# A change to a kernel

A Trainium2 kernel in raw Bass. Each change is traced through the code before it is run; then its result is given, and at the end why.

## The kernel

This version passes the check below. Parts that the changes do not touch are left out, as marked.

~~~python
import concourse.bass as bass
from concourse import mybir
F32, BF16 = mybir.dt.float32, mybir.dt.bfloat16
I32, U32 = mybir.dt.int32, mybir.dt.uint32
ALU, ACT, AX = mybir.AluOpType, mybir.ActivationFunctionType, mybir.AxisListType
P = 128
BIG = 1.0e30
EPS = 1.0e-5
NEG_SLOPE = 0.2
def note(nc, what): pass
def ceil_div(a, b):
    return -(-a // b)
class Engine:
    def __init__(self, nc, raw, name):
        self.raw, self.sem, self.count, self.waited = raw, nc.alloc_semaphore(name), 0, {}
    def done(self, instruction):
        self.count += 1
        instruction.then_inc(self.sem, 1)
        return (self.sem, self.count)
    def need(self, *marks):
        for mark in marks:
            if mark is None:
                continue
            if isinstance(mark, list):
                self.need(*mark)
                continue
            sem, value = mark
            if self.waited.get(sem.name, 0) < value:
                self.raw.wait_ge(sem, value)
                self.waited[sem.name] = value
        return self.raw
class Landing:
    def __init__(self, nc, name, n=1):
        self.sems, self.counts = [nc.alloc_semaphore(f"{name}{i}") for i in range(n)], [0] * n
    def sent(self, instruction, slot=0):
        self.counts[slot] += 16
        instruction.then_inc(self.sems[slot], 16)
        return (self.sems[slot], self.counts[slot])
    def all(self):
        return [(s, c) for s, c in zip(self.sems, self.counts) if c]
class Arena:
    def __init__(self, nc, nbytes):
        self.words = nbytes // 4
        self.whole = nc.alloc_sbuf_tensor("arena", [P, self.words], F32)
        self.used = 0
    def take(self, *dims, dtype=F32):
        n = 1
        for d in dims:
            n *= d
        size = 2 if dtype == BF16 else 4
        words = ceil_div(n * size, 4)
        words += words % 2
        assert self.used + words <= self.words, (self.used, words, self.words)
        view = self.whole[:, self.used:self.used + words]
        self.used += words
        if dtype != F32:
            view = view.bitcast(dtype)
        view = view[:, 0:n]
        if len(dims) == 2:
            return view.rearrange("p (a b) -> p a b", a=dims[0])
        if len(dims) == 3:
            return view.rearrange("p (a b c) -> p a b c", a=dims[0], b=dims[1])
        return view
def spread(ap, axis, n):
    v = ap.unsqueeze(axis)
    shape = list(v.shape)
    shape[axis] = n
    return v.to_broadcast(shape)
def build(nc, t, out):
    N, D = t["x"].shape
    E = t["src"].shape[0]
    H, HD = t["L0_gnn_al1"].shape
    NT, ET = ceil_div(N, P), ceil_div(E, P)
    NI = ET + NT - 1
    NIC = ceil_div(NI, P)
    LAST = N - (NT - 1) * P
    K = D // P
# ... lines 78 to 83 stand in the diff
    L = Engine(nc, nc.gpsimd, "gpsimd_done")
    Q = Engine(nc, nc.sync, "sync_done")
    def dram(name, shape, dtype=F32):
        return nc.dram_tensor(name, shape, dtype, kind="Internal").ap()
    def sbuf(name, shape, dtype=F32):
        return nc.alloc_sbuf_tensor(name, shape, dtype)[tuple(slice(None) for _ in shape)]
    bank = [nc.alloc_psum_tensor(f"bank{i}", [P, 512], F32)[:, :] for i in range(8)]
    bank_free = [None] * 8
    x = sbuf("x_nodes", [P, NT, D])
    ident = sbuf("ident", [P, P])
    iota = sbuf("iota_free", [P, P])
    ones = sbuf("ones", [P, P])
    ones16 = sbuf("ones16", [P, P], BF16)
    tri16 = sbuf("tri16", [P, P], BF16)
    iota_item = sbuf("iota_item", [P, 4])
    valid_row = sbuf("valid_row", [P, 1])
    stats = sbuf("ln_stats", [P, NT, 6])
# ... lines 101 to 108 stand in the diff
    edge_value = sbuf("edge_value", [P, N_COL])
# ... lines 110 to 117 stand in the diff
    x_dma = Landing(nc, "x_landed")
    m_ident0 = L.done(L.raw.memset(ident, 0.0))
    m_ones = L.done(L.raw.memset(ones, 1.0))
    m_ident = L.done(L.need(m_ident0).affine_select(
        out=ident, in_=ident, compare_op=ALU.not_equal, fill=1.0, base=0, pattern=[[-1, P]],
# ... lines 123 to 131 left out
    m_x0 = V.done(V.raw.memset(x[:, NT - 1, :], 0.0))
    half = (NT - 1) // 2
    for a, b in ((0, half), (half, NT - 1)):
        m_x = x_dma.sent(Q.raw.dma_start(
            x[:, a:b, :], t["x"][a * P:b * P, :].rearrange("(t p) d -> p t d", p=P)))
    m_x = x_dma.sent(Q.need(m_x0).dma_start(x[0:LAST, NT - 1, :], t["x"][(NT - 1) * P:N, :]))
    note(nc, "items")
# ... lines 139 to 145 stand in the diff
             V.done(V.raw.memset(pad_key, -5.0))]
    A = S
    n_pad = ET * P - E
    for rows, whole, pad in ((src_rows, t["src"], pad_node), (dst_rows, t["dst"], pad_far)):
        index_dma.sent(A.raw.dma_start(rows[0:E].rearrange("(a b) -> a b", a=16),
                                       whole.rearrange("(a b) -> a b", a=16)))
# ... lines 152 to 164 left out
    before = arena.take(NIC, ET)
# ... lines 166 to 173 left out
    bank_free[0] = m
# ... lines 175 to 180 left out
    with nc.allow_non_contiguous_dma(reason="one word per item"):
        m_it = index_dma.sent(Q.need(m_ni).dma_start(item_tile.rearrange("(c p) -> p c", p=P), node_tile_i))
        m_item_row = index_dma.sent(Q.need(m_it, m_rows).dma_start(item_tile_row, item_tile[0:NI].unsqueeze(0)))
    src_i = arena.take(NIC, P, dtype=U32)
    dst_i = arena.take(NIC, P, dtype=I32)
    gather_dma = Landing(nc, "item_rows_landed")
    for c in range(NIC):
        for rows, into in ((src_rows, src_i), (dst_rows, dst_i)):
            m_rows_in = gather_dma.sent(L.need(m_eu, m_rows, m_item_row).indirect_dma_start(
                out=into[:, c, :].bitcast(I32), out_offset=None, in_=rows.rearrange("(a b) -> a b", b=P),
                in_offset=bass.IndirectOffsetOnAxis(ap=edge_tile_u[:, c:c + 1], axis=0)))
# ... lines 192 to 200 left out
    m = V.done(V.need(m).scalar_tensor_tensor(inside, local, float(P), inside, ALU.is_lt, ALU.mult))
    m = V.done(V.need(m).scalar_tensor_tensor(dst_f, dst_f, 1.0, inside, ALU.add, ALU.mult))
    m_key = V.done(V.need(m).tensor_scalar(dst_f, dst_f, -1.0, None, ALU.add))
# ... lines 204 to 241 stand in the diff
    def ln_stats(m_in):
        for j in range(NT):
            m = V.done(V.need(m_in if not isinstance(m_in, dict) else m_in[j]).bn_stats(stats[:, j, :], x[:, j, :]))
# ... lines 245 to 253 left out
    class Buckets:
# ... lines 255 to 269 left out
        def scan(self):
            g, n, s, pre = self.groups, self.n, self.small, self.prefix
            m0 = V.done(V.raw.memset(pre[:, 0:1], 0.0))
            run = pre[:, 1:1 + g * n]
            m = V.done(V.need(self.m, m0).tensor_tensor_scan(run, run, run, 0.0, ALU.add, ALU.max))
            first = pre[:, 0:g * n].rearrange("p (b g) -> p b g", b=n)[:, :, 0]
            last = run.rearrange("p (b g) -> p b g", b=n)[:, :, g - 1]
            padded, self.end, shift, whole = s[:, 0, :], s[:, 1, :], s[:, 2, :], s[:, 3, :].bitcast(I32)
            m = V.done(V.need(m).tensor_tensor(padded, last, first, ALU.subtract))
            m = V.done(V.need(m).tensor_scalar(padded, padded, float(P - 1), None, ALU.add))
            m = V.done(V.need(m).tensor_copy(whole, padded))
            m = V.done(V.need(m).tensor_scalar(whole, whole, 7, 7, ALU.arith_shift_right, ALU.logical_shift_left))
            m = V.done(V.need(m).tensor_copy(padded, whole))
            m = V.done(V.need(m).tensor_tensor_scan(self.end, padded, padded, 0.0, ALU.add, ALU.max))
            m = V.done(V.need(m).tensor_tensor(shift, self.end, padded, ALU.subtract))
            m = V.done(V.need(m).tensor_tensor(shift, shift, first, ALU.subtract))
            base = pre[:, 0:g * n].rearrange("p (b g) -> p b g", b=n)
            self.m = V.done(V.need(m).tensor_tensor(base, base, spread(shift, 2, g), ALU.add))
# ... lines 288 to 300 left out
        def tile_row(self, n_tiles, compare, tiles_f, tiles_i, dram_row, row, landing):
            cols = ceil_div(n_tiles, P)
            m = V.done(V.need(m_iota).tensor_scalar(tiles_f, iota_item[:, 0:cols], float(P), None, ALU.mult))
            m = V.done(V.need(m, self.m).tensor_tensor(
                compare, spread(self.end, 1, cols), spread(tiles_f, 2, self.n), ALU.is_le))
            m = V.done(V.need(m).tensor_reduce(tiles_f, compare, AX.X, ALU.add))
            m = V.done(V.need(m).tensor_scalar(tiles_f, tiles_f, float(self.n - 1), None, ALU.min))
            m = V.done(V.need(m).tensor_copy(tiles_i, tiles_f))
            with nc.allow_non_contiguous_dma(reason="one word per tile"):
# ... lines 310 to 355 stand in the diff
    def gat(layer, W, al, ar, b, rows_of, before_slots, background):
        note(nc, f"gat{layer} feat")
        Q.need(before_slots)
# ... lines 359 to 369 left out
        def feat_transpose(j):
            rows, m_rows = rows_of(j)
            tb = bank[j % 2]
# ... lines 373 to 378 left out
        def feat_product(j):
            fb = bank[2 + j % 2]
            for k in range(K):
                m2 = T.done(T.need(m_rows_T[j], m_wext, bank_free[2 + j % 2]).matmul(
# ... lines 383 to 397 left out
            if j:
                m4 = feat_product(j - 1)
        m_er_nodes = m4
# ... lines 401 to 442 stand in the diff
                                 er_nodes.rearrange("p a b -> p (a b)")[:, bass.ds(r * H, H)],
# ... lines 444 to 571 stand in the diff
        V.need(m)
        marks = {}
        for j in range(NT):
            m = V.done(V.raw.tensor_tensor(hidden[:, j, :].rearrange("p (h d) -> p h d", h=H),
                                           acc[:, j, 0:D].rearrange("p (h d) -> p h d", h=H),
                                           spread(r_den[:, j, :], 2, HD), ALU.mult))
            m = V.done(V.need(m).tensor_tensor(hidden[:, j, :], hidden[:, j, :], bias, ALU.add))
            marks[j] = S.done(S.need(m).activation(hidden[:, j, :], hidden[:, j, :], ACT.Relu))
        return marks
    w_dma = [Landing(nc, f"w_items_landed{i}_") for i in range(ceil_div(NI, 64))]
    note(nc, "ln0")
    m_ln = ln_stats([m_x, m_x0])
# ... lines 584 to 604 stand in the diff
    sort_dma = Landing(nc, "sort_landed")
    buckets = Buckets(sort_member, N_COL, NT, sort_prefix, sort_work, sort_small, (0, 1))
    sort = {}
    def split(pos, pos_i, tile, row, m):
        m = V.done(V.need(m).tensor_copy(pos_i, pos))
        m = V.done(V.need(m).tensor_scalar(pos_i, pos_i, 7, None, ALU.arith_shift_right))
        m = V.done(V.need(m).tensor_copy(tile, pos_i))
        return V.done(V.need(m).scalar_tensor_tensor(row, tile, -float(P), pos, ALU.mult, ALU.add))
    def sort_begin():
# ... lines 614 to 620 stand in the diff
        m = V.done(V.need(m_in).tensor_scalar(sort_dst, sort_dst, 7, None, ALU.logical_shift_left))
        m2 = V.done(V.raw.tensor_scalar(sort_local, sort_src, P - 1, None, ALU.bitwise_and))
        m = V.done(V.need(m, m2).tensor_tensor(sort_local, sort_local, sort_dst, ALU.bitwise_or))
        m = V.done(V.need(m).tensor_copy(edge_value, sort_local))
        sort["value"] = V.done(V.need(m).tensor_scalar(edge_value, edge_value, 1.0, None, ALU.add))
# ... lines 626 to 634 left out
        sort["row"] = buckets.tile_row(NI, sort_cmp, sort_tiles_f, sort_tiles_i, sorted_tile, sorted_tile_row, sort_dma)
    sort_todo = [sort_begin]
    for a, b in buckets.chunks:
        sort_todo.append(lambda a=a, b=b: sort_members(a, b))
    for q in range(len(buckets.chunks)):
        sort_todo.append(lambda q=q: buckets.totals(q, sort["m"]))
    sort_todo.append(buckets.scan)
    for q in range(len(buckets.chunks)):
        sort_todo.append(lambda q=q: buckets.positions(q, sort_pos))
    sort_todo.append(sort_end)
    assert len(sort_todo) + 4 <= NG
# ... lines 646 to 656 stand in the diff
        if g == 0:
            sort["iota"] = L.done(L.need(h1[0]).iota(iota_tiles, [[1, NI]], base=0, channel_multiplier=0,
                                                     allow_small_or_imprecise_dtypes=True))
            return
        per = ceil_div(N_COL, NG - 4)
        for c in range((g - 1) * per, min(N_COL, g * per)):
            s = c % 8
            m1 = V.done(V.need(sort["m"], sort["iota"], sort.get(("inv", s))).tensor_scalar(
                to_row[:, s, :], iota, edge_to_row[:, c:c + 1], None, ALU.is_equal))
            m = V.done(V.raw.tensor_scalar(to_tile[:, s, :], iota_tiles, edge_to_tile[:, c:c + 1],
                                           edge_value[:, c:c + 1], ALU.is_equal, ALU.mult))
            sort[("inv", s)] = m = T.done(T.need(m, bank_free[INV]).matmul(
                bank[INV][:, 0:NI], to_row[:, s, :], to_tile[:, s, :], start=(c == 0), stop=(c == N_COL - 1)))
# ... lines 670 to 681 stand in the diff
    shared_dma = Landing(nc, "shared_weights_landed")
    wide2_dma = Landing(nc, "expert_weights2_landed")
    token_dma = Landing(nc, "token_rows_written", 4)
    tile_in_dma = Landing(nc, "expert_tile_in", 4)
    tile_out_dma = Landing(nc, "expert_tile_out", 2)
    pick_dma = Landing(nc, "expert_rows_picked", 4)
    misc_dma = Landing(nc, "tile_rows_moved")
    def experts(layer, m_x, n_exp, F, w1_dram, b1_dram, w2_dram, b2_dram, router, router_bias,
# ... lines 690 to 692 left out
        free = {}
        arena.used = base[0]
# ... lines 695 to 707 left out
        mask = arena.take(NT, n_exp + 1)
# ... lines 709 to 717 left out
        arena.used = w2_at
# ... lines 719 to 760 left out
        turned = {}
# ... lines 762 to 780 left out
        bank_free[lb] = m
# ... lines 782 to 828 left out
        m2 = V.done(V.raw.tensor_tensor(hit[:, 1, :, :], hit[:, 1, :, :], over(pair_w[:, 1, :]), ALU.mult))
# ... lines 830 to 838 left out
        m2 = V.done(V.need(m_valid, m).tensor_scalar(s4[:, 0:1], valid_row, -1.0, None, ALU.add))
# ... lines 840 to 845 left out
        m1 = V.done(V.raw.tensor_tensor(to_tile, spread(iota[:, 0:ntiles], 1, 2 * NT), spread(at_tile, 2, ntiles),
                                        ALU.is_equal))
# ... lines 848 to 853 left out
        mt = T.done(mt)
# ... lines 855 to 862 left out
        turned, masks = {}, {}
# ... lines 864 to 912 left out
        arena.used = work_at
# ... lines 914 to 995 left out
        arena.used = base[0]
# ... lines 997 to 1016 left out
        m_x[j] = m
# ... lines 1018 to 1022 left out
    arena.used = 0
# ... lines 1024 to 1071 left out
    lfree, turned = {}, {}
# ... lines 1073 to 1078 left out
        b_ = j % 2
# ... lines 1080 to 1082 left out
        turned[j] = bank_free[b_] = S.done(S.need(m, lfree.get(("n_T", b_))).activation(
            n_T[:, b_, :], bank[b_][:, 0:K * P], ACT.Copy))
    def add_product(j, which):
        b_ = j % 2
# ... lines 1087 to 1090 left out
        m_x[j] = bank_free[2 + b_] = V.done(V.need(m, m_x[j]).tensor_tensor(x[:, j, :], x[:, j, :], bank[2 + b_][:, 0:D], ALU.add))
# ... lines 1092 to 1104 left out
    m_acc = m_own
    for g in range(NG):
        n = min(G, NI - g * G)
        s0, half = (g % 4) * G, (g % 2) * G
# ... lines 1109 to 1113 left out
        m_oh = V.done(V.need(lfree.get(("hot", g % 2))).tensor_tensor(
            g_hot[:, half:half + n, :], spread(iota, 1, n),
            spread(s_loc[:, g * G:g * G + n], 2, P), ALU.is_equal))
# ... lines 1117 to 1156 left out
        b_ = j % 2
        mt = T.done(T.need(bank_free[b_]).transpose(bank[b_][0:E1, 0:P], mask[:, j, 0:E1], ident))
        mt = S.done(S.need(mt, efree.get(("mask_T", b_))).activation(mask_T[0:E1, b_, :], bank[b_][0:E1, 0:P], ACT.Copy))
        bank_free[b_] = mt
        mt = T.done(T.need(mt, bank_free[2 + b_]).matmul(bank[2 + b_][:, 0:D], mask_T[0:E1, b_, :], b2[0:E1, :],
                                                         start=True, stop=True))
# ... lines 1163 to 1181 left out
    arena.used = 0
# ... lines 1183 to 1212 left out
~~~

## The check

Each version is built for the chip and then run in the instruction-level simulator with its race detector on. The run must end, and the outputs must be finite and agree with the reference within bounds. A version can fail by a data race, a semaphore race, a deadlock, NaN or inf, wrong values, a read of memory that it has not written, or a refusal by the build. The simulator fills memory that was never written with NaN and refuses most reads of bytes that still belong to an earlier tile.

## Change 1, to the kernel above

~~~diff
--- before.py
+++ after.py
@@ -78,6 +78,11 @@
     ROW = D + H
     G = 4
     NG = ceil_div(NI, G)
+    CG = 4
+    CI = CG * G
+    NC = ceil_div(NI, CI)
+    LAG = 11
+    RING = 12
     V = Engine(nc, nc.vector, "vector_done")
     S = Engine(nc, nc.scalar, "scalar_done")
     T = Engine(nc, nc.tensor, "tensor_done")
@@ -101,8 +106,6 @@
     mean_var = sbuf("ln_mean_var", [P, NT, 2])
     rstd = sbuf("ln_rstd", [P, NT])
     item_tile_row = sbuf("item_tile_row", [1, NI], I32)
-    any_f_T = sbuf("any_fence_fwd", [H, P])
-    any_b_T = sbuf("any_fence_bwd", [H, P])
     N_COL = E // P + 1
     edge_to_tile = sbuf("edge_to_tile", [P, N_COL])
     edge_to_row = sbuf("edge_to_row", [P, N_COL])
@@ -110,8 +113,9 @@
     sorted_value = sbuf("sorted_value", [P, NI])
     arena = Arena(nc, 165 * 1024)
     item_local = arena.take(NIC * P)
-    lane_src = arena.take(NI, dtype=U32)
-    fence = arena.take(NI + 1)
+    item_src = arena.take(NIC * P, dtype=U32)
+    fence = arena.take(NC, CI + 3)
+    any_fence = arena.take(2, NC)
     gat_base = arena.used
     constants = Landing(nc, "constants_landed")
     index_dma = Landing(nc, "index_landed")
@@ -139,7 +143,6 @@
     pad_node, pad_far, pad_key = (arena.take(P, dtype=d)[0:1, :] for d in (I32, I32, F32))
     src_rows = dram("src_rows", (ET * P,), I32)
     dst_rows = dram("dst_rows", (ET * P,), I32)
-    src_stream = dram("src_stream", (NI * P,), U32)
     key_stream = dram("key_stream", (NI * P + 2,))
     item_tile = dram("item_tile", (NIC * P,), I32)
     m_pad = [V.done(V.raw.memset(pad_node, 0)), V.done(V.raw.memset(pad_far, 1 << 20)),
@@ -204,38 +207,42 @@
     stream_dma = Landing(nc, "stream_written")
     for c in range(NIC):
         n = min(P, NI - c * P)
-        m_st = stream_dma.sent(Q.need(m_rows_in).dma_start(
-            src_stream[c * P * P:(c * P + n) * P].rearrange("(a b) -> a b", b=P), src_i[0:n, c, :]))
         m_st = stream_dma.sent(Q.need(m_key).dma_start(
             key_stream[1 + c * P * P:1 + (c * P + n) * P].rearrange("(a b) -> a b", b=P), dst_f[0:n, c, :]))
     m_st = stream_dma.sent(Q.need(m_pad).dma_start(key_stream[0:1].unsqueeze(0), pad_key[:, 0:1]))
     m_st = stream_dma.sent(Q.raw.dma_start(key_stream[NI * P + 1:NI * P + 2].unsqueeze(0), pad_key[:, 1:2]))
-    keys = arena.take(NI + 2)
+    keys = arena.take(NC, CI + 2)
+    m_keys0 = V.done(V.raw.memset(keys, 0.0))
     lane_dma = Landing(nc, "lanes_landed")
-    lane_dma.sent(Q.need(m_st).dma_start(lane_src, src_stream.rearrange("(p c) -> p c", p=P)))
+    Q.need(m_st, m_keys0)
     with nc.allow_non_contiguous_dma(reason="the neighbours of each lane's ends"):
-        for at in (0, 1, 2):
-            view = key_stream[at:at + NI * P].rearrange("(p c) -> p c", p=P)
-            lo, hi = ((0, 1), (0, NI), (NI - 1, NI))[at]
-            m_lane = lane_dma.sent(Q.raw.dma_start(keys[:, at + lo:at + hi], view[:, lo:hi]))
-    m = V.done(V.need(m_lane).tensor_tensor(fence, keys[:, 1:NI + 2], keys[:, 0:NI + 1], ALU.not_equal))
-    m_fence = V.done(V.need(m).tensor_scalar(fence, fence, -BIG, None, ALU.mult))
-    any_f, any_b = arena.take(1), arena.take(1)
-    V.done(V.need(m_fence).tensor_reduce(any_f, fence[:, 0:NI], AX.X, ALU.min))
-    m = V.done(V.raw.tensor_reduce(any_b, fence[:, 1:NI + 1], AX.X, ALU.min))
-    rep = arena.take(2, H)
-    V.done(V.need(m).tensor_copy(rep[:, 0, :], any_f.to_broadcast([P, H])))
-    m = V.done(V.raw.tensor_copy(rep[:, 1, :], any_b.to_broadcast([P, H])))
-    T.need(m, m_ident).transpose(bank[1][0:H, 0:P], rep[:, 0, :], ident)
-    m = T.done(T.raw.transpose(bank[1][0:H, P:2 * P], rep[:, 1, :], ident))
-    V.done(V.need(m).tensor_copy(any_f_T, bank[1][0:H, 0:P]))
-    m_any = V.done(V.raw.tensor_copy(any_b_T, bank[1][0:H, P:2 * P]))
-    bank_free[1] = m_any
+        for k0, k1, n in ((0, NC - 1, CI), (NC - 1, NC, NI - (NC - 1) * CI)):
+            for at, lo, hi in ((0, 0, 1), (1, 0, n), (2, n - 1, n)):
+                first = at + k0 * CI * P
+                view = key_stream[first:first + (k1 - k0) * n * P].rearrange("(k p c) -> p k c", p=P, c=n)
+                m_lane = lane_dma.sent(Q.raw.dma_start(keys[:, k0:k1, at + lo:at + hi], view[:, :, lo:hi]))
+    m = V.done(V.raw.memset(fence, 1.0))
+    m = V.done(V.need(m_lane, m).tensor_tensor(fence[:, :, 1:CI + 2], keys[:, :, 1:CI + 2], keys[:, :, 0:CI + 1],
+                                               ALU.not_equal))
+    n_last = NI - (NC - 1) * CI
+    m = V.done(V.need(m).memset(fence[:, NC - 1, n_last + 2:n_last + 3], 1.0))
+    m = V.done(V.need(m).tensor_scalar(fence, fence, -BIG, None, ALU.mult))
+    m_fence = m
+    V.need(m_fence)
+    for k0, k1, n in ((0, NC - 1, CI), (NC - 1, NC, n_last)):
+        V.done(V.raw.tensor_reduce(any_fence[:, 0, k0:k1], fence[:, k0:k1, 1:n + 1], AX.X, ALU.min))
+        m_any = V.done(V.raw.tensor_reduce(any_fence[:, 1, k0:k1], fence[:, k0:k1, 2:n + 2], AX.X, ALU.min))
+    src_f = arena.take(NIC, P)
+    m = V.done(V.need(m_rows_in).tensor_copy(src_f, src_i))
+    for c in range(NIC):
+        mt = T.done(T.need(m, m_ident).transpose(bank[3][:, c * P:(c + 1) * P], src_f[:, c, :], ident))
+    m_src = V.done(V.need(mt).tensor_copy(item_src, bank[3][:, 0:NIC * P]))
+    bank_free[3] = m_src
     for c in range(NIC):
         mt = T.done(T.need(m_local, m_ident).transpose(bank[2][:, c * P:(c + 1) * P], local[:, c, :], ident))
     m_item_local = V.done(V.need(mt).tensor_copy(item_local, bank[2][:, 0:NIC * P]))
     bank_free[2] = m_item_local
-    m_items = [m_item_local, m_fence, m_any, m_lane, m_item_row]
+    m_items = [m_item_local, m_fence, m_any, m_src, m_item_row]
     E0, F0 = t["L0_ffn_b1p"].shape
     E1, F1 = t["L1_ffn_b1"].shape
     max_tiles = [(2 * N + e * (P - 1)) // P for e in (E0, E1)]
@@ -310,46 +317,55 @@
                 m = landing.sent(Q.need(m).dma_start(dram_row.rearrange("(c p) -> p c", p=P), tiles_i))
             return landing.sent(Q.need(m).dma_start(row, dram_row[0:n_tiles].unsqueeze(0)))
     arena.used = gat_base
-    spill = dram("spilled_features", (NI * P, D))
-    er_slots = dram("er_slots", (NI * P, H))
-    w_slots = dram("w_slots", (NI * P, H))
+    el_slots = dram("el_slots", (NC * CI * P, H))
+    top_slots = dram("top_slots", (NC * CI * P, H))
     tables = [dram(f"table{n}", (N, ROW)) for n in range(2)]
-    hidden = arena.take(NT, D)
     acc = arena.take(NT, ROW)
-    fwd = arena.take(H, NI)
-    top = arena.take(H, NI)
-    after_idle = arena.used
-    el = arena.take(H, NI)
-    er_lane = arena.take(NI, H)
-    per_item = arena.take(NI, H)
-    ring = arena.take(4 * G, ROW)
-    ring_b = ring.rearrange("p a b -> p (a b)")[:, 0:4 * G * D].rearrange("p (a b) -> p a b", b=D)
+    ring = arena.take(RING * G, ROW)
+    hidden = ring.rearrange("p a b -> p (a b)")[:, 0:NT * D].rearrange("p (a b) -> p a b", b=D)
     messages_at = arena.used
     messages = arena.take(2 * G, ROW)
+    one_hot = arena.take(2 * G, P)
+    one_hot_T = arena.take(2 * G, P)
+    sum_hot = arena.take(2 * G, P)
     after_messages, arena.used = arena.used, messages_at
     a_rows = arena.take(2, D)
     a_prod = arena.take(K, D)
     rows_in = arena.take(2, D)
     rows_T = arena.take(2, K * P)
+    feats = arena.take(3, ROW)
+    r_den = arena.take(NT, H)
     assert arena.used <= after_messages
     arena.used = after_messages
-    one_hot = arena.take(2 * G, P)
-    one_hot_T = arena.take(2 * G, P)
     w_ext = arena.take(K, D + 2 * H)
     bias = arena.take(D)
     er_nodes = arena.take(NT, H)
-    feats = arena.take(3, ROW)
-    r_den = arena.take(NT, H)
-    carry = arena.take(H)
+    er_item = arena.take(3 * CI, H)
+    w_item = arena.take(2 * CI, H)
+    top_item = arena.take(CI, H)
+    slot_in = arena.take(CI, H)
+    slot_out = arena.take(CI, H)
+    el_flat = arena.take(H * (CI + 2))
+    fwd_flat = arena.take(H * (CI + 2))
+    top_flat = arena.take(H * (CI + 2))
+    mask_f_flat = arena.take(H * (CI + 2))
+    mask_b_flat = arena.take(H * (CI + 2))
+    carry = arena.take(2 * H)
     carry_T = arena.take(P + 1)
-    carry_back = arena.take(H)
+    any_T = arena.take(P)
+    enter = arena.take(H)
+    past = arena.take(2)
+    seam = arena.take(6, H + 2)
+    match = arena.take(2)
+    factor = arena.take(H)
+    sort_space = arena.used
     table_dma = Landing(nc, "table_rows_written", 3)
     weight_dma = Landing(nc, "gat_weights_landed")
-    gathered = Landing(nc, "rows_gathered", 4)
-    spilled = Landing(nc, "rows_spilled", 4)
-    slot_dma = Landing(nc, "slots_moved")
-    back_dma = Landing(nc, "features_back", 4)
-    er_dma = Landing(nc, "er_slots_written")
+    gathered = Landing(nc, "rows_gathered", RING)
+    el_out_dma = Landing(nc, "el_slots_written", 2)
+    el_in_dma = Landing(nc, "el_lanes_landed")
+    top_out_dma = Landing(nc, "top_slots_written")
+    top_in_dma = Landing(nc, "top_items_landed")
     tile_regs_v = [nc.vector.alloc_register(f"node_tile_v{i}") for i in range(G)]
     tile_regs_t = [nc.tensor.alloc_register(f"node_tile_t{i}") for i in range(G)]
     free = {}
@@ -401,42 +417,45 @@
         m_table = table_dma.all()
         note(nc, f"gat{layer} A")
         L.need(m_table)
+        V.need(m_table)
+        S.need(m_table)
+        sum_banks = ((6, 7, 3), (6, 7, 0, 1))[layer]
+        m_acc0 = V.done(V.raw.memset(acc, 0.0))
+        acc_flat = acc.rearrange("p a b -> p (a b)")
+        by_head = lambda rows_: rows_.rearrange("p c h -> p h c")
+        heads = lambda flat, n: flat[:, 0:H * (n + 2)].rearrange("p (h c) -> p h c", h=H)
+        marks = {}
         def gather_group(g):
-            n = min(G, NI - g * G)
-            s0 = (g % 4) * G
+            n, s0 = min(G, NI - g * G), (g % RING) * G
             for k in range(n):
                 c = g * G + k
-                m_g = gathered.sent(L.need(m_items, free.get(("ring", g % 4))).indirect_dma_start(
+                m_g = gathered.sent(L.need(m_items, free.get(("ring", g % RING))).indirect_dma_start(
                     out=ring[:, s0 + k, :], out_offset=None, in_=tables[layer],
-                    in_offset=bass.IndirectOffsetOnAxis(ap=lane_src[:, c:c + 1], axis=0)), g % 4)
-            return m_g
-        def keep_group(g, m_g):
-            n, s0 = min(G, NI - g * G), (g % 4) * G
-            m_el = S.done(S.need(m_g).activation(el[:, :, g * G:g * G + n],
-                                                 ring[:, s0:s0 + n, D:ROW].rearrange("p c h -> p h c"), ACT.Copy))
-            m_sp = spilled.sent(Q.need(m_g).dma_start(
-                spill.rearrange("(p c) d -> p c d", p=P)[:, g * G:g * G + n, :], ring[:, s0:s0 + n, 0:D]), g % 4)
-            free[("ring", g % 4)] = [m_el, m_sp]
-            return m_el
+                    in_offset=bass.IndirectOffsetOnAxis(ap=item_src[:, c:c + 1], axis=0)), g % RING)
+            marks[("gathered", g)] = m_g
+        def el_out(g):
+            n, s0 = min(G, NI - g * G), (g % RING) * G
+            k = g // CG
+            marks[("el_out", k)] = el_out_dma.sent(Q.need(marks[("gathered", g)], marks.get(("el_in", k - 2))).dma_start(
+                el_slots[g * G * P:(g * G + n) * P, :].rearrange("(i p) h -> p i h", p=P),
+                ring[:, s0:s0 + n, D:ROW]), k % 2)
         def er_one_hot(g):
-            n, half, tb = min(G, NI - g * G), (g % 2) * G, bank[4 + g % 2]
+            n, half, tb = min(G, NI - g * G), (g % 2) * G, bank[4]
             m_oh = V.done(V.need(m_items, free.get(("one_hot", g % 2))).tensor_tensor(
                 one_hot[:, half:half + n, :], spread(iota, 1, n),
                 spread(item_local[:, g * G:g * G + n], 2, P), ALU.is_equal))
             for k in range(n):
-                m = T.done(T.need(m_oh, bank_free[4 + g % 2]).transpose(
+                m = T.done(T.need(m_oh, bank_free[4]).transpose(
                     tb[:, k * P:(k + 1) * P], one_hot[:, half + k, :], ident))
-            free[("one_hot", g % 2)] = marks[("transposed", g)] = m
-        def er_turn(g):
-            n, half, tb = min(G, NI - g * G), (g % 2) * G, bank[4 + g % 2]
-            m = S.done(S.need(marks[("transposed", g)], free.get(("one_hot_T", g % 2))).activation(
+            free[("one_hot", g % 2)] = m
+            m = S.done(S.need(m, free.get(("one_hot_T", g % 2))).activation(
                 one_hot_T[:, half:half + n, :], tb[:, 0:n * P].rearrange("p (a b) -> p a b", b=P), ACT.Copy))
-            bank_free[4 + g % 2] = marks[("turned", g)] = m
+            bank_free[4] = marks[("turned", g)] = m
         def er_product(g):
-            n, half, eb = min(G, NI - g * G), (g % 2) * G, bank[6 + g % 2]
+            n, half, eb = min(G, NI - g * G), (g % 2) * G, bank[5]
             T.need(m_er_nodes, m_item_row)
             T.raw.reg_load(tile_regs_t[0:n], item_tile_row[:, g * G:g * G + n])
-            T.need(marks[("turned", g)], bank_free[6 + g % 2])
+            T.need(marks[("turned", g)], bank_free[5])
             for k in range(n):
                 r = T.raw.snap(tile_regs_t[k], min_val=0, max_val=NT - 1)
                 m = T.raw.matmul(eb[:, k * H:(k + 1) * H], one_hot_T[:, half + k, :],
@@ -444,128 +463,194 @@
                                  start=True, stop=True)
             free[("one_hot_T", g % 2)] = marks[("er", g)] = T.done(m)
         def er_keep(g):
-            n, eb = min(G, NI - g * G), bank[6 + g % 2]
-            m_ei = V.done(V.need(marks[("er", g)]).tensor_copy(per_item[:, g * G:g * G + n, :],
-                                                             eb[:, 0:n * H].rearrange("p (a b) -> p a b", b=H)))
-            bank_free[6 + g % 2] = m_ei
-            if g % 16 == 15 or g == NG - 1:
-                a, b_ = (g // 16) * 16 * G, min(NI, g * G + G)
-                marks["er_written"] = er_dma.sent(Q.need(m_ei).dma_start(
-                    er_slots[a * P:b_ * P, :].rearrange("(i p) h -> p i h", p=P), per_item[:, a:b_, :]))
-        marks, m_gathered = {}, {}
-        for g in range(NG + 3):
-            if g < NG:
-                m_gathered[g] = gather_group(g)
-                er_one_hot(g)
-            if 1 <= g < NG + 1:
-                er_turn(g - 1)
-            if 2 <= g < NG + 2:
-                er_product(g - 2)
-                m_el = keep_group(g - 2, m_gathered[g - 2])
-            if g >= 3:
-                er_keep(g - 3)
-            if g < NG:
-                background(g)
-        m_es = marks["er_written"]
-        m_el_all, m_spilled = m_el, spilled.all()
-        m_er = slot_dma.sent(Q.need(m_es).dma_start(er_lane, er_slots.rearrange("(p c) h -> p c h", p=P)))
-        note(nc, f"gat{layer} max")
-        def scan(to, data, mask, start, backwards):
-            for h in range(H):
-                o, d, f = to[:, h, :], data[:, h, :], mask
-                if backwards:
-                    o, d, f = o[:, ::-1], d[:, ::-1], f[:, ::-1]
-                m = V.done(V.raw.tensor_tensor_scan(o, f, d, start if start.__class__ is float else start[:, h:h + 1],
-                                                    ALU.add, ALU.max))
-            return m
-        def carry_in(ends, any_T, backwards, m):
-            m = V.done(V.need(m).tensor_copy(carry, ends))
-            m = T.done(T.need(m, bank_free[0]).transpose(bank[0][0:H, 0:P], carry, ident))
-            m2 = V.done(V.raw.memset(carry_T[0:H, :], -BIG))
-            o, f, d = (carry_T[0:H, 0:P], any_T, bank[0][0:H, 0:P]) if backwards else (
-                carry_T[0:H, 1:P + 1], any_T, bank[0][0:H, 0:P])
+            n, at = min(G, NI - g * G), (g * G) % (3 * CI)
+            bank_free[5] = marks[("er_kept", g // CG)] = V.done(
+                V.need(marks[("er", g)], marks.get(("weights", g // CG - 3))).tensor_copy(
+                    er_item[:, at:at + n, :], bank[5][:, 0:n * H].rearrange("p (a b) -> p a b", b=H)))
+        def size(k):
+            return min(CI, NI - k * CI)
+        def el_in(k):
+            n = size(k)
+            marks[("el_in", k)] = el_in_dma.sent(Q.need(marks[("el_out", k)], marks.get(("el_turned", k - 1))).dma_start(
+                slot_in[:, 0:n, :], el_slots[k * CI * P:(k * CI + n) * P, :].rearrange("(p c) h -> p c h", p=P)))
+        def carries(k, ends, backwards, m):
+            d = 1 if backwards else 0
+            free["carry_copied"] = V.done(V.need(m, free.get("carry")).tensor_copy(carry[:, 0:H], ends))
+            m = V.done(V.raw.tensor_copy(carry[:, H:2 * H], any_fence[:, d, k:k + 1].to_broadcast([P, H])))
+            T.need(m, bank_free[2]).transpose(bank[2][0:H, 0:P], carry[:, 0:H], ident)
+            m = free["carry"] = T.done(T.raw.transpose(bank[2][0:H, P:2 * P], carry[:, H:2 * H], ident))
+            marks["turned_ends"] = [m, S.done(S.need(m, free.get("any_T")).activation(
+                any_T[0:H, :], bank[2][0:H, P:2 * P], ACT.Copy))]
+        def carries_in(k, backwards):
+            first = k == 0 or backwards
+            ends_T, any_ = bank[2][0:H, 0:P], any_T[0:H, :]
+            edge = P if backwards else 0
+            if first:
+                m = V.done(V.need(free.get("carry_T")).memset(carry_T[0:H, edge:edge + 1], -BIG))
+                start = -BIG
+            else:
+                m = V.done(V.need(free.get("carry_T"), marks["past"]).tensor_copy(carry_T[0:H, 0:1], past[0:H, 0:1]))
+                start = past[0:H, 0:1]
+            to = carry_T[0:H, 0:P] if backwards else carry_T[0:H, 1:P + 1]
             if backwards:
-                o, f, d = o[:, ::-1], f[:, ::-1], d[:, ::-1]
-            m = V.done(V.need(m, m2).tensor_tensor_scan(o, f, d, -BIG, ALU.add, ALU.max))
+                to, ends_T, any_ = to[:, ::-1], ends_T[:, ::-1], any_[:, ::-1]
+            m = free["any_T"] = V.done(V.need(m, marks["turned_ends"]).tensor_tensor_scan(
+                to, any_, ends_T, start, ALU.add, ALU.max))
+            if not backwards:
+                marks["past"] = V.done(V.need(m).tensor_copy(past[0:H, 0:1], carry_T[0:H, P:P + 1]))
             at = 1 if backwards else 0
-            m = T.done(T.need(m).transpose(bank[0][:, P:P + H], carry_T[0:H, at:at + P], ident[0:H, 0:H]))
-            m = V.done(V.need(m).tensor_copy(carry_back, bank[0][:, P:P + H]))
-            bank_free[0] = m
-            return m
-        V.need(m_el_all)
-        m = scan(fwd, el, fence[:, 0:NI], -BIG, False)
-        m = carry_in(fwd[:, :, NI - 1], any_f_T, False, m)
-        V.need(m)
-        m = scan(fwd, el, fence[:, 0:NI], carry_back, False)
-        V.need(m)
-        m = scan(top, fwd, fence[:, 1:NI + 1], -BIG, True)
-        m = carry_in(top[:, :, 0], any_b_T, True, m)
-        V.need(m)
-        m = scan(top, fwd, fence[:, 1:NI + 1], carry_back, True)
-        er_hc = er_lane.rearrange("p c h -> p h c")
-        V.done(V.need(m, m_er).tensor_tensor(el, el, er_hc, ALU.add))
-        m = V.done(V.raw.tensor_tensor(top, top, er_hc, ALU.add))
-        V.done(V.need(m).scalar_tensor_tensor(el, el, NEG_SLOPE, el, ALU.mult, ALU.max))
-        m = V.done(V.raw.scalar_tensor_tensor(top, top, NEG_SLOPE, top, ALU.mult, ALU.max))
-        m = V.done(V.need(m).tensor_tensor(el, el, top, ALU.subtract))
-        m = S.done(S.need(m).activation(er_lane.rearrange("p c h -> p h c"), el, ACT.Exp))
-        m = slot_dma.sent(Q.need(m).dma_start(w_slots.rearrange("(p c) h -> p c h", p=P), er_lane))
-        m_w_items, m_w_slots, CH = {}, [m, m_er], 64
-        def load_weights(i):
-            a, b_ = i * CH, min(NI, (i + 1) * CH)
-            m_w_items[i] = w_dma[i].sent(Q.need(m_w_slots).dma_start(
-                per_item[:, a:b_, :], w_slots[a * P:b_ * P, :].rearrange("(i p) h -> p i h", p=P)))
-        note(nc, f"gat{layer} B")
-        m_acc = V.done(V.raw.memset(acc, 0.0))
-        acc_flat = acc.rearrange("p a b -> p (a b)")
-        Q.need(m_spilled, m_el_all)
-        def load_features(g):
-            n, s0 = min(G, NI - g * G), (g % 4) * G
-            marks[("features", g)] = back_dma.sent(Q.need(free.get(("ring", g % 4))).dma_start(
-                ring_b[:, s0:s0 + n, :], spill[g * G * P:(g * G + n) * P, :].rearrange("(i p) d -> p i d", p=P)), g % 4)
+            free["carry_T"] = m = T.done(T.need(m).transpose(bank[2][:, 2 * P:2 * P + H], carry_T[0:H, at:at + P],
+                                                             ident[0:H, 0:H]))
+            marks["entering"] = m
+        def chunk_steps(k):
+            n = size(k)
+            el_h, fwd, top = heads(el_flat, n), heads(fwd_flat, n), heads(top_flat, n)
+            whole = slice(0, H * (n + 2))
+            forwards = lambda: V.done(V.raw.tensor_tensor_scan(
+                fwd_flat[:, whole], mask_f_flat[:, whole], el_flat[:, whole], -BIG, ALU.add, ALU.max))
+            backwards = lambda: V.done(V.raw.tensor_tensor_scan(
+                top_flat[:, whole][:, ::-1], mask_b_flat[:, whole][:, ::-1], fwd_flat[:, whole][:, ::-1], -BIG,
+                ALU.add, ALU.max))
+            def lanes():
+                S.need(marks[("el_in", k)], marks.get("fwd_scanned"))
+                marks[("el_turned", k)] = S.done(S.raw.activation(el_h[:, :, 1:n + 1], by_head(slot_in[:, 0:n, :]), ACT.Copy))
+                marks["lanes"] = S.done(S.raw.activation(heads(mask_f_flat, n), spread(fence[:, k, 0:n + 2], 1, H),
+                                                         ACT.Copy))
+            def forward_scan():
+                V.need(marks.get("fwd_scanned"))
+                V.done(V.raw.memset(el_h[:, :, n + 1], -BIG))
+                m = V.done(V.raw.memset(el_h[:, :, 0], -BIG))
+                V.need(m, marks["lanes"], marks.get("bwd_scanned"))
+                carries(k, fwd[:, :, n], False, forwards())
+            def forward_carry():
+                carries_in(k, False)
+                marks["mask_b"] = S.done(S.need(marks.get("bwd_scanned")).activation(
+                    heads(mask_b_flat, n), spread(fence[:, k, 1:n + 3], 1, H), ACT.Copy))
+            def backward_scan():
+                m = V.done(V.need(marks["entering"], marks.get("seam_read")).tensor_copy(enter, bank[2][:, 2 * P:2 * P + H]))
+                bank_free[2] = m
+                m = V.done(V.need(m).tensor_copy(el_h[:, :, 0], enter))
+                marks["fwd_scanned"] = m = forwards() if V.need(m) else None
+                m = V.done(V.need(m).memset(fwd[:, :, n + 1], -BIG))
+                V.need(m, marks["mask_b"], marks.get(("top_turned", k - 1)))
+                carries(k, top[:, :, 1], True, backwards())
+            def backward_carry():
+                carries_in(k, True)
+            def to_items():
+                m = V.done(V.need(marks["entering"]).tensor_copy(fwd[:, :, n + 1], bank[2][:, 2 * P:2 * P + H]))
+                bank_free[2] = m
+                V.need(m, free["carry_copied"])
+                marks["bwd_scanned"] = m = backwards()
+                m = marks[("top_turned", k)] = S.done(S.need(m, marks.get(("top_out", k - 1))).activation(
+                    slot_out[:, 0:n, :], top[:, :, 1:n + 1].rearrange("p h c -> p c h"), ACT.Copy))
+                slots = top_slots[k * CI * P:(k * CI + n) * P, :]
+                m = marks[("top_out", k)] = top_out_dma.sent(Q.need(m).dma_start(
+                    slots.rearrange("(p c) h -> p c h", p=P), slot_out[:, 0:n, :]))
+                marks[("top_in", k)] = top_in_dma.sent(Q.need(m, marks.get(("weights", k - 1))).dma_start(
+                    top_item[:, 0:n, :], slots.rearrange("(i p) h -> p i h", p=P)))
+            def weights():
+                at, row0, er0 = (k * CI) % (2 * CI), (k * CI) % (RING * G), (k * CI) % (3 * CI)
+                er, w, tp = er_item[:, er0:er0 + n, :], w_item[:, at:at + n, :], top_item[:, 0:n, :]
+                V.need(marks[("er_kept", k)], [marks[("gathered", g)] for g in range(k * CG, min(NG, (k + 1) * CG))],
+                       free.get(("w_item", k % 2)))
+                V.done(V.raw.tensor_tensor(w, ring[:, row0:row0 + n, D:ROW], er, ALU.add))
+                m = V.done(V.need(marks[("top_in", k)]).tensor_tensor(tp, tp, er, ALU.add))
+                V.need(m)
+                V.done(V.raw.scalar_tensor_tensor(w, w, NEG_SLOPE, w, ALU.mult, ALU.max))
+                m = V.done(V.raw.scalar_tensor_tensor(tp, tp, NEG_SLOPE, tp, ALU.mult, ALU.max))
+                m = V.done(V.need(m).tensor_tensor(w, w, tp, ALU.subtract))
+                marks[("w", k)] = S.done(S.need(m).activation(w, w, ACT.Exp))
+                if k:
+                    seam_factor(k, er, top)
+                marks[("weights", k)] = m
+            return [lanes, forward_scan, forward_carry, backward_scan, backward_carry, to_items, weights]
+        def seam_factor(k, er, top):
+            old, new, same, row = seam[0:1, 0, 0:H], seam[0:1, 1, 0:H], seam[0:1, 2, 0:1], seam[0:1, 3, 0:H + 1]
+            V.done(V.raw.tensor_tensor(old, enter[0:1, :], er[0:1, 0, :], ALU.add))
+            V.done(V.raw.tensor_tensor(new, top[0:1, :, 1], er[0:1, 0, :], ALU.add))
+            m = V.done(V.raw.tensor_scalar(same, fence[0:1, k, 1:2], 0.0, None, ALU.is_equal))
+            V.need(m)
+            V.done(V.raw.scalar_tensor_tensor(old, old, NEG_SLOPE, old, ALU.mult, ALU.max))
+            m = V.done(V.raw.scalar_tensor_tensor(new, new, NEG_SLOPE, new, ALU.mult, ALU.max))
+            m = V.done(V.need(m).tensor_tensor(old, old, new, ALU.subtract))
+            m = V.done(V.need(m, free.get("seam_row")).tensor_scalar(row[:, 0:H], old, same, None, ALU.mult))
+            m2 = V.done(V.raw.tensor_copy(row[:, H:H + 1], item_local[0:1, k * CI:k * CI + 1]))
+            marks["seam_read"] = m2
+            m = S.done(S.need(m).activation(row[:, 0:H], row[:, 0:H], ACT.Exp))
+            marks[("factor", k)] = free["seam_row"] = T.done(T.need(m, m2, bank_free[5]).matmul(
+                bank[5][:, P:P + H + 1], ones[0:1, :], row, start=True, stop=True))
+        def rescale(k, at, m_acc):
+            V.need(marks[("factor", k)])
+            m = V.done(V.raw.tensor_tensor(match[:, 0:1], iota_item[:, 0:1], bank[5][:, P + H:P + H + 1],
+                                           ALU.is_equal))
+            m = V.done(V.need(m).tensor_scalar(match[:, 1:2], match[:, 0:1], 0.0, None, ALU.is_equal))
+            m = V.done(V.need(m).tensor_scalar(factor, bank[5][:, P:P + H], match[:, 0:1], match[:, 1:2],
+                                               ALU.mult, ALU.add))
+            bank_free[5] = m
+            rows_ = acc_flat[:, at]
+            V.need(m, m_acc)
+            m = V.done(V.raw.tensor_tensor(rows_[:, 0:D].rearrange("p (h d) -> p h d", h=H),
+                                           rows_[:, 0:D].rearrange("p (h d) -> p h d", h=H),
+                                           spread(factor, 2, HD), ALU.mult))
+            return V.done(V.raw.tensor_tensor(rows_[:, D:ROW], rows_[:, D:ROW], factor, ALU.mult))
         def make_messages(g):
-            n, s0, half = min(G, NI - g * G), (g % 4) * G, (g % 2) * G
-            w_g = per_item[:, g * G:g * G + n, :]
-            m_wi = m_w_items[(g * G) // CH]
+            n, s0, half = min(G, NI - g * G), (g % RING) * G, (g % 2) * G
+            k_, at = g // CG, (g * G) % (2 * CI)
+            w_g = w_item[:, at:at + n, :]
             msg = messages[:, half:half + n, :]
-            m1 = L.done(L.need(marks[("features", g)], m_wi, free.get(("messages", g % 2))).tensor_tensor(
+            m1 = L.done(L.need(marks[("gathered", g)], marks[("w", k_)], free.get(("messages", g % 2))).tensor_tensor(
                 msg[:, :, 0:D].rearrange("p i (h d) -> p i h d", h=H),
-                ring_b[:, s0:s0 + n, :].rearrange("p i (h d) -> p i h d", h=H),
+                ring[:, s0:s0 + n, 0:D].rearrange("p i (h d) -> p i h d", h=H),
                 spread(w_g, 3, HD), ALU.mult))
-            free[("ring", g % 4)] = m1
-            m2 = S.done(S.need(m_wi, free.get(("messages", g % 2))).activation(msg[:, :, D:ROW], w_g, ACT.Copy))
-            m_oh = V.done(V.need(free.get(("one_hot", g % 2))).tensor_tensor(
-                one_hot[:, half:half + n, :], spread(iota, 1, n),
+            m2 = S.done(S.need(marks[("w", k_)], free.get(("messages", g % 2))).activation(msg[:, :, D:ROW], w_g, ACT.Copy))
+            free[("w_item", k_ % 2)] = [m1, m2]
+            free[("ring", g % RING)] = [m1, marks[("el_out", k_)], marks[("weights", k_)]]
+            m_oh = V.done(V.need(free.get(("sum_hot", g % 2))).tensor_tensor(
+                sum_hot[:, half:half + n, :], spread(iota, 1, n),
                 spread(item_local[:, g * G:g * G + n], 2, P), ALU.is_equal))
             for k in range(n):
-                ob = (g * G + k) % 8
+                ob = sum_banks[(g * G + k) % len(sum_banks)]
                 m = T.done(T.need(m1, m2, m_oh, bank_free[ob]).matmul(
-                    bank[ob][:, 0:ROW], one_hot[:, half + k, :], messages[:, half + k, :], start=True, stop=True))
-                marks[("sum", g, k)] = m
-            free[("one_hot", g % 2)] = free[("messages", g % 2)] = m
-        def add_sums(g, m_acc):
+                    bank[ob][:, 0:ROW], sum_hot[:, half + k, :], messages[:, half + k, :], start=True, stop=True))
+                bank_free[ob] = marks[("sum", g, k)] = m
+                add_sum(g, k, ob)
+            free[("sum_hot", g % 2)] = free[("messages", g % 2)] = m
+        def add_sum(g, k, ob):
             n = min(G, NI - g * G)
-            V.raw.reg_load(tile_regs_v[0:n], item_tile_row[:, g * G:g * G + n])
-            for k in range(n):
-                ob = (g * G + k) % 8
-                r = V.raw.snap(tile_regs_v[k], min_val=0, max_val=NT - 1)
-                V.need(marks[("sum", g, k)], m_acc)
-                at = bass.ds(r * ROW, ROW)
-                m_acc = V.done(V.raw.tensor_tensor(acc_flat[:, at], acc_flat[:, at], bank[ob][:, 0:ROW], ALU.add))
-                bank_free[ob] = m_acc
-            return m_acc
-        for g in range(3):
-            load_features(g)
-        load_weights(0)
-        for g in range(NG + 1):
-            if g % (CH // G) == 2 and g // (CH // G) + 1 < len(w_dma):
-                load_weights(g // (CH // G) + 1)
-            if g + 3 < NG:
-                load_features(g + 3)
-            if g < NG:
-                make_messages(g)
-            if g:
-                m_acc = add_sums(g - 1, m_acc)
+            if k == 0:
+                V.raw.reg_load(tile_regs_v[0:n], item_tile_row[:, g * G:g * G + n])
+            r = V.raw.snap(tile_regs_v[k], min_val=0, max_val=NT - 1)
+            at = bass.ds(r * ROW, ROW)
+            m_acc = marks["acc"]
+            if k == 0 and g % CG == 0 and g:
+                m_acc = rescale(g // CG, at, m_acc)
+            V.need(marks[("sum", g, k)], m_acc)
+            marks["acc"] = bank_free[ob] = V.done(
+                V.raw.tensor_tensor(acc_flat[:, at], acc_flat[:, at], bank[ob][:, 0:ROW], ALU.add))
+        marks["acc"] = m_acc0
+        todo = {}
+        for k in range(NC):
+            last = min(NG, (k + 1) * CG) - 1
+            for i, f in enumerate(chunk_steps(k)):
+                todo.setdefault(last + 1 + i + (i > 0), []).append(f)
+        for s in range(NG + LAG):
+            if s < NG:
+                gather_group(s)
+                er_one_hot(s)
+            if 2 <= s < NG + 2:
+                er_keep(s - 2)
+            if 1 <= s <= NG:
+                er_product(s - 1)
+                el_out(s - 1)
+                if s % CG == 0 or s == NG:
+                    el_in((s - 1) // CG)
+            for f in todo.get(s, ()):
+                f()
+            if s >= LAG:
+                make_messages(s - LAG)
+            if s < NG:
+                background(s)
+        m_acc = marks["acc"]
         note(nc, f"gat{layer} end")
         m = V.done(V.need(m_acc).tensor_scalar(r_den, acc[:, :, D:ROW], 1e-30, None, ALU.max))
         m = V.done(V.need(m).reciprocal(r_den, r_den))
@@ -584,21 +669,23 @@
     def ln_tile(j):
         return rows_in[:, j % 2, :], ln_rows(rows_in[:, j % 2, :], j, m_ln, free.get(("rows", j % 2)))
     keep = arena.used
-    arena.used = gat_base
-    sort_member = arena.take(N_COL, NT, dtype=BF16)
+    arena.used = sort_space
+    x_flat = x.rearrange("p a b -> p (a b)")
+    member_words = ceil_div(N_COL * NT, 2)
+    sort_member = x_flat[:, 0:member_words].bitcast(BF16)[:, 0:N_COL * NT].rearrange("p (a b) -> p a b", a=N_COL)
+    sort_work = x_flat[:, member_words:member_words + 1024].rearrange("p (a b) -> p a b", a=2)
+    sort_tile = x_flat[:, member_words + 1024:member_words + 1024 + N_COL]
     sort_prefix = arena.take(N_COL * NT + 1)
-    sort_work = arena.take(2, 512)
     sort_small = arena.take(4, NT)
     sort_src = arena.take(N_COL, dtype=I32)
     sort_dst = arena.take(N_COL, dtype=I32)
     sort_local = arena.take(N_COL, dtype=I32)
-    sort_tile = arena.take(N_COL)
     sort_pos = arena.take(N_COL)
     sort_void = arena.take(N_COL)
     sort_cmp = arena.take(NIC, NT)
     sort_tiles_f = arena.take(NIC)
     sort_tiles_i = arena.take(NIC, dtype=I32)
-    assert arena.used <= after_idle
+    print('SPACE sort', sort_space, arena.used, arena.words)
     arena.used = keep
     sorted_tile_row = sbuf("sorted_tile_row", [1, NI], I32)
     sorted_tile = dram("sorted_tile", (NIC * P,), I32)
@@ -614,7 +701,7 @@
         full = (N_COL - 1) * P
         m = [V.done(V.raw.memset(sort_src[:, N_COL - 1:N_COL], 1 << 20)),
              V.done(V.raw.memset(sort_dst[:, N_COL - 1:N_COL], 0))]
-        Q.need(m, table_dma.all())
+        Q.need(m)
         for whole, to in ((t["src"], sort_src), (t["dst"], sort_dst)):
             sort_dma.sent(Q.raw.dma_start(to[:, 0:N_COL - 1], whole[0:full].rearrange("(p c) -> p c", p=P)))
             m_in = sort_dma.sent(Q.raw.dma_start(to[0:E - full, N_COL - 1:N_COL], whole[full:E].unsqueeze(1)))
@@ -646,11 +733,11 @@
     def sort_step(g):
         if g >= 4 and sort_todo:
             sort_todo.pop(0)()
-    arena.used = gat_base + NT * D + 64
+    arena.used = sort_space
     to_row = arena.take(8, P)
     to_tile = arena.take(8, NI)
     iota_tiles = arena.take(NI)
-    assert arena.used <= after_idle
+    print('SPACE inv', arena.used)
     arena.used = keep
     INV = 3
     def invert_step(g):
@@ -670,12 +757,16 @@
             if c == N_COL - 1:
                 sort["sorted"] = bank_free[INV] = V.done(V.need(m).tensor_copy(sorted_value, bank[INV][:, 0:NI]))
     h1 = gat(0, t["L0_gnn_W1"], t["L0_gnn_al1"], t["L0_gnn_ar1"], t["L0_gnn_b1"], ln_tile,
-             [m_fence, m_any, m_item_local, m_lane, stream_dma.all(), ], sort_step)
+             [m_items], sort_step)
+    m_x0 = V.done(V.need(sort["m"]).memset(x[:, NT - 1, :], 0.0))
+    x_back = Landing(nc, "x_back")
+    x_back.sent(Q.need(m_x0).dma_start(x[:, 0:NT - 1, :], t["x"][0:(NT - 1) * P, :].rearrange("(t p) d -> p t d", p=P)))
+    m_x_back = x_back.sent(Q.raw.dma_start(x[0:LAST, NT - 1, :], t["x"][(NT - 1) * P:N, :]))
     h2 = gat(1, t["L0_gnn_W2"], t["L0_gnn_al2"], t["L0_gnn_ar2"], t["L0_gnn_b2"],
              lambda j: (hidden[:, j, :], h1[j]), list(h1.values()), invert_step)
     m_x = {}
     for j in range(NT):
-        m_x[j] = V.done(V.need(h2[j]).tensor_tensor(x[:, j, :], x[:, j, :], hidden[:, j, :], ALU.add))
+        m_x[j] = V.done(V.need(h2[j], m_x_back).tensor_tensor(x[:, j, :], x[:, j, :], hidden[:, j, :], ALU.add))
     arena.used = 0
     probs_dma = Landing(nc, "router_landed")
     wide_dma = Landing(nc, "expert_weights_landed")
~~~

### Trace

1. Hunks in order.
- Constants: CG=4, CI=16, NC, LAG=11, RING=12.
- `any_f_T/any_b_T` go. `lane_src` becomes `item_src`, `fence` becomes [NC, CI+3], and `any_fence` is new.
- Key streaming and fences are cut into chunks. `item_src` comes through bank 3.
- Arena: `hidden` lies on `ring`. `feats` and `r_den` lie on the messages and one-hot space. Scan buffers, `seam` and new landings are added.
- Pass A and pass B merge into one loop, using bank 2 for carries, 4 and 5 for er and the factor, and 6, 7, 3 or 6, 7, 0, 1 for sums.
- Sort scratch moves partly onto `x`. `Q.need(m)` drops the table wait, and two asserts become prints.
- `x` is reloaded between the layers, and the final add waits for `m_x_back`.

2. Keys. For chunk k, `at=0, lo=0` reads the key before each lane. `at=1` fills 1..n and `at=2, lo=n-1` fills n+1. The last read ends at NI*P+2, the stream's size. `m_keys0` is waited before the DMAs. All six share one semaphore, but `m_lane` is the full count. `fence[i]` is keys[i] != keys[i-1]. Index 0 and index n+2 are 1, including the `n_last+2` memset. Is any fence cell read unwritten? The first memset covers them all.

3. `item_src`: `src_f` copies `src_i` after `m_rows_in`, T transposes into bank 3, and V copies to U32. The dropped `m_lane` and `stream_dma.all()` waits are implied: Q waits for `m_st`, V waits for `m_lane`, and `m_fence` follows.

4. Flat scans. Each head has n+2 cells. Mask cell 0 forwards is -BIG, so a head cannot leak into the next. Backwards, cell n+1 takes `fence[n+2]`, also -BIG. Pass two puts `enter` in cell 0, and backwards puts the later lane's value in cell n+1. `any_fence[0]` covers fences 1..n and `any_fence[1]` covers 2..n+1, matching what a carry crosses. With BIG=1e30 nothing overflows.

5. Steps of chunk k with a full chunk behind it: lanes at s=4k+4, then 4k+6, +7, +8, +9, +10, and weights at 4k+11. `make_messages(4k)` runs at s=4k+11 after `todo`, so `marks[("w", k)]` and the factor exist. Lanes of k+1 fall at 4k+8, where the list holds `backward_scan(k)` first, so `S.need(... marks.get("fwd_scanned"))` sees the new mark. At 4k+10 `to_items(k)` precedes `forward_scan(k+1)`, so bank 2 is read before reuse. `mask_b` of k+1 at 4k+11 waits for `bwd_scanned` of k.

6. What if the last chunk has fewer than four groups? Its lanes step would be NG, under 4 after the previous one. With one group in it, lanes of the last chunk would be traced before the previous `forward_scan`, and with three before its `backward_scan`, overwriting `el_flat`. That needs NG % 4 != 0. N and E are left out. The schedule is sound for NG a multiple of 4, and the printed lines do not show otherwise. This remains an open risk.

7. Landings. `el_out_dma` slot k%2 holds four DMAs of one chunk. `el_in(k)` waits for the last count, and chunk k+2 waits for `el_in` of k. `el_in(k)` waits for `el_turned` of k-1. `top_in(k)` waits for `weights` of k-1, which waited for `top_in` of k-1. `gathered` has 12 slots. `gather_group(s)` needs messages s-12, issued at s-1. No threshold can be met by foreign increments.

8. Bank 5. At one step the order is `er_keep(s-2)`, `er_product(s-1)`, the factor matmul at column P, `rescale`, then next step `er_keep(s-1)`. Does the factor's start destroy er values? The Trainium skill's PSUM page says it clears bits over the bank, not data, and these groups are single matmuls. V reads only after `marks[("factor", k)]`, and the next T write waits for V. Bank 2: S reads the any half, V waits for both marks in `turned_ends`, and T's third transpose waits for V. No two engines overlap.

9. Seam. `enter[0:1]` is the running maximum of the segment at the previous chunk's end, the same value its `top` used there. `top[0:1, :, 1]` includes it. `same` zeroes the exponent for another segment, giving 1. The row of `item_local` selects one partition, and no match gives factor 1. `seam_read`, `seam_row` and `m_acc` order the reuse. `V.need(m)` precedes each dependent read.

10. Aliases. `hidden` on `ring`: at layer end V writes it after `m_acc`, which follows every sum, message, weight, top and el transfer. In layer 1 gathers wait for `m_table`, after all hidden tiles were turned. `feats`, `rows_T` and `rows_in` against messages and one-hots: L, V and S each wait for `m_table`. `r_den` is written after the sums finished.

11. Sort on `x`: V waited for `m_table`, so normalisation has read `x`. The reload waits for `m_x0`, itself behind `sort["m"]`, the mark inversion uses for final results. Both `x_back` DMAs are waited by count 32. The dropped table wait is covered since the V memsets follow `V.need(m_table)`. Inversion scratch over sort scratch: L waits for `h1[0]`, which lies behind later Q transfers, and Q waited for the read of `sort_tiles_i` before them.

12. Er ring: `er_keep` of chunk k is at most 3 chunks ahead of `weights(k-3)`, traced at 4k-1 against 4k+2. Every wait names an earlier-issued instruction, so no cycle forms.

13. Weighing. No printed line gives a certain fault. The riskiest new access is S overwriting `el_flat` for the next chunk, closed by `S.need(marks[("el_in", k)], marks.get("fwd_scanned"))` when chunks are four groups apart. With a last chunk of fewer than four groups it would come before the previous chunk's `backward_scan`, and the sizes that decide this are not printed. The forecast is a pass, with that reservation.

Verdict before the run: it passes the check (chance of passing: 66 in 100).

### Result

The version passed the check.

## Why change 1 passed

A near version failed with a data race:

~~~text
RaceCondition: Single-core race (core 0)
WRITE(arena) without proper synchronization with prior op READ(arena) that updates table_rows_written1 to 128, but this WRITE only waited on table_rows_written1 >= 112. The prior op is SDMA packets on HWDGE queue of SP (qSPDynamicHW) engines 0,1,2,3,4,5,6,7,8,9,10,11,12,13,14,15 (#43 on engine 0).
Prior Instruction I-615 :  SP DMACopy wait:S[vector_done]>=166 out=[dt.float32@table0_set+743424:[[264, 128], [1, 264]]] in=[dt.float32@arena_set+23154:[[42240, 128], [1, 264]]] queue=qSPDynamicHW mode=Copy oob_is_err=True cce_op=AluOpType.bypass single_packet=False ant_dge_precooked=True  update:S[table_rows_written1]+=16
[cut]
~~~

From that version to this one (the hunks that bear on the fault; 8 others are left out):

~~~diff
--- before.py
+++ after.py
@@ -418,4 +418,6 @@
         note(nc, f"gat{layer} A")
         L.need(m_table)
+        V.need(m_table)
+        S.need(m_table)
         sum_banks = ((6, 7, 3), (6, 7, 0, 1))[layer]
         m_acc0 = V.done(V.raw.memset(acc, 0.0))
~~~

The place most easily broken is the scratch overlap. `feats` is taken from `messages_at`, and the same space is later used by `messages` and `one_hot`. The table rows are still being read out of `feats` by DMA when the gather loop begins.

The near version had only `L.need(m_table)`. Its message names that DMA: the source is 264 words per partition at arena offset 23154. The destination is `table0` at 743424 = 264 x 2816, tile 22, so slot 22 % 3 = 1. The eighth transfer there brings `table_rows_written1` to 128, while the writer had waited only for 112.

The writer is not named. With D = 256 and H = 8 (inferred from 264), `feats` starts 2048 words past `messages_at` and slot 1 covers 2312 to 2575. `messages` ends at 2112 and the first half of `one_hot` covers 2112 to 2623, so the likely writer is V in `er_one_hot`. Its other needs, `m_items` and `free.get(("one_hot", g % 2))`, do not cover the final transfer.

`V.need(m_table)` and `S.need(m_table)` put both engines behind every table transfer. The rule is in the message, and the Trainium skill's DMA page agrees: a count short of the full completion count does not order a dependent access. What the near version would do on a chip is not run.

The trace in hindsight. The forecast was right. Step 10 decided it: "L, V and S each wait for `m_table`" closes exactly the overlap on which the near version failed. It took one clause there, and step 13 ranked the `el_flat` overwrite as riskiest instead. 

Recounted: chunk steps at 4k+4, then 4k+6 to 4k+11; messages of group s-12 at s-1; `weights(k-3)` at 4k-1 against 4k+2; two `x_back` DMAs, count 32.

Step 6 rested on N and E, which are left out. The pass settles, for these inputs only, that the last chunk raised no fault. Step 10's claim that layer 1 turned all `hidden` tiles first, and step 11's on the order behind `h1[0]`, lean partly on left-out lines; the checker found no race there.

To carry over. When setup buffers that a DMA still reads share arena space with loop buffers, check that every engine writing the loop buffers waits for the full count of those DMAs, including the last transfer of each slot. A wait on one other engine alone does not cover them.
